# A change to a kernel

A Trainium2 kernel in Tile for eight cores. Each change is traced through the code before it is run; then its result is given, and at the end why.

## The inputs

From the reference program:

~~~python
kernel_name = 'mk_adj_resnorm_d2_adj_512_871908'
def setup_float32(seed: int = 0):
    np.random.seed(seed)
    _w = jnp.asarray
    def _rec_inputs():
        import jax
        import jax.numpy as jnp
        _gk = jax.random.key(0)
        x = -0.001547 + 1.001 * jax.random.normal(jax.random.fold_in(_gk, 1), (128, 128, 512), jnp.float32)
        _a = jax.random.bernoulli(jax.random.fold_in(_gk, 2), 0.0625, (128, 128))
        _a = jnp.logical_or(_a, jnp.swapaxes(_a, -1, -2))
        _a = jnp.logical_or(_a, jnp.eye(128, dtype=bool))
        _af = _a.astype(jnp.float32)
        _af = _af * jax.random.uniform(jax.random.fold_in(_gk, 3), (128, 128), jnp.float32, 0.05, 0.237401)
        adj = _af
        return x, adj
    x, adj = _rec_inputs()
    def _L0_gnn_setup():
        import jax, jax.numpy as jnp
        import numpy as np
        key = jax.random.key(0)
        k1, k2, k3, k4 = jax.random.split(key, 4)
        B, D, N = (4, 128, 512)
        scale = 1.0 / np.sqrt(2 * D)
        x = jax.random.normal(k1, (B, D, N), dtype=jnp.float32)
        W1 = jax.random.normal(k2, (D, D), dtype=jnp.float32) * scale
        W2 = jax.random.normal(k3, (D, D), dtype=jnp.float32) * scale
        b = jax.random.normal(k4, (D,), dtype=jnp.float32) * scale
        return {'x': x, 'W1': W1, 'W2': W2, 'b': b}
    _L0_gnn_all = _L0_gnn_setup()
    _L0_gnn_in = {k: v for k, v in _L0_gnn_all.items() if k in ('b', )}
    del _L0_gnn_all
    def _L1_gnn_setup():
        import jax, jax.numpy as jnp
        import numpy as np
        B, N, D, H = (16, 1025, 512, 8)
        LN_EPS = 1e-05
        def _make_mask(key, n):
            n_proto = n - 1
            adj = jax.random.bernoulli(key, 0.03, (n_proto, n_proto)).astype(jnp.float32)
            adj = jnp.clip(adj + adj.T + jnp.eye(n_proto, dtype=jnp.float32), 0.0, 1.0)
            mask = jnp.zeros((n, n), dtype=jnp.float32)
            mask = mask.at[0, :].set(1.0).at[:, 0].set(1.0)
            mask = mask.at[1:, 1:].set(adj)
            return mask
        key = jax.random.key(0)
        ks = jax.random.split(key, 7)
        s = 1.0 / np.sqrt(D)
        return {'x': jax.random.normal(ks[0], (B, N, D), dtype=jnp.float32), 'w_qkv': jax.random.uniform(ks[1], (D, 3 * D), dtype=jnp.float32, minval=-s, maxval=s), 'w_proj': jax.random.uniform(ks[2], (D, D), dtype=jnp.float32, minval=-s, maxval=s), 'b_proj': jnp.zeros((D,), dtype=jnp.float32), 'ln_gamma': jnp.ones((D,), dtype=jnp.float32), 'ln_beta': jnp.zeros((D,), dtype=jnp.float32), 'attn_mask': _make_mask(ks[3], N)}
    _L1_gnn_all = _L1_gnn_setup()
    _L1_gnn_in = {k: v for k, v in _L1_gnn_all.items() if k in ('w_qkv', 'w_proj', 'b_proj', 'ln_gamma', 'ln_beta', )}
    del _L1_gnn_all
    return {
        "x": x,
        "adj": adj,
        "L0_gnn_b": _L0_gnn_in["b"],
        "L1_gnn_w_qkv": _L1_gnn_in["w_qkv"],
        "L1_gnn_w_proj": _L1_gnn_in["w_proj"],
        "L1_gnn_b_proj": _L1_gnn_in["b_proj"],
        "L1_gnn_ln_gamma": _L1_gnn_in["ln_gamma"],
        "L1_gnn_ln_beta": _L1_gnn_in["ln_beta"],
    }
def setup_inputs():
    return {k: jnp.asarray(v).astype(jnp.bfloat16) for k, v in setup_float32(0).items()}
~~~

## The kernel

This version passes the check below.

~~~python
from concourse import bass, mybir
from concourse.libnrt import PhysicalAddress, get_dma_mask_from_physical, logical_to_physical_core_id
BF = mybir.dt.bfloat16
F32 = mybir.dt.float32
ALU = mybir.AluOpType
ACTF = mybir.ActivationFunctionType
AX = mybir.AxisListType
PSUM = mybir.dt.float32
N_ARMS = 128
NB = 16
EPS = 1e-5
CHUNKS = [4, 4, 4, 2, 1, 1]
def input_shard_spec():
    return {"x": (("core_a", "core_b", "hbm"), None, None)}
def route(arm, frm, to):
    base = arm.logical - arm.logical % 8
    node = arm.pa.node_id % 2
    s = logical_to_physical_core_id(base + frm, node)
    t = logical_to_physical_core_id(base + to, node)
    return PhysicalAddress.from_phys(t), get_dma_mask_from_physical(s, t)
def kernel(tc, ins, outs):
    from contextlib import ExitStack
    nc = tc.nc
    out = outs[0]
    ET = mybir.EngineType
    x = ins["x"]
    with ExitStack() as es:
        cpool = es.enter_context(tc.sbuf_pool(name="const", bufs=1))
        rpool = es.enter_context(tc.sbuf_pool(name="recv", bufs=1))
        sb = es.enter_context(tc.sbuf_pool(name="sb", bufs=2))
        sm = es.enter_context(tc.sbuf_pool(name="sm", bufs=4))
        pmm = es.enter_context(tc.psum_pool(name="pmm", bufs=4))
        patt = es.enter_context(tc.psum_pool(name="patt", bufs=2))
        dpool = es.enter_context(tc.tile_pool(name="dram", bufs=1, space=bass.MemoryType.DRAM))
        recv = [
            (dpool.tile([7, 128, n, 512], BF, name=f"recv{c}") if c < 2
             else rpool.tile([128, 7, n, 512], BF, name=f"recv{c}"))
            for c, n in enumerate(CHUNKS)
        ]
        def slot(c, q):
            return recv[c][q] if c < 2 else recv[c][:, q]
        outt = [rpool.tile([128, n, 512], BF, name=f"outt{c}") for c, n in enumerate(CHUNKS)]
        cc = es.enter_context(
            tc.collective(replica_groups=[list(range(8))], shared_outs=[t[:] for t in recv], sems=len(CHUNKS))
        )
        adj = cpool.tile([128, 128], BF, name="adj")
        nc.sync.dma_start(out=adj[:], in_=ins["adj"][:, :])
        xg = []
        for g in range(4):
            t = cpool.tile([128, 4, 512], BF, name=f"x{g}")
            xg.append(t)
        for b in range(4):
            nc.sync.dma_start(out=xg[0][:, b], in_=x[b])
        wqkv = [cpool.tile([128, 1536], BF, name=f"wqkv{k}") for k in range(4)]
        wpr = cpool.tile([128, 4, 512], BF, name="wpr")
        for k in range(4):
            nc.scalar.dma_start(out=wqkv[k][:], in_=ins["L1_gnn_w_qkv"][128 * k:128 * (k + 1), :])
        bvec = cpool.tile([128, 1], BF, name="bvec")
        nc.gpsimd.dma_start(out=bvec[:], in_=ins["L0_gnn_b"].rearrange("(p o) -> p o", o=1))
        for g in range(1, 4):
            nc.sync.dma_start(out=xg[g][:], in_=x[4 * g:4 * g + 4].rearrange("b p f -> p b f"))
        nc.sync.dma_start(out=wpr[:], in_=ins["L1_gnn_w_proj"].rearrange("(k p) n -> p k n", p=128))
        rows = cpool.tile([128, 3, 512], BF, name="rows")
        for i, nm in enumerate(["L1_gnn_b_proj", "L1_gnn_ln_gamma", "L1_gnn_ln_beta"]):
            nc.sync.dma_start(out=rows[:, i], in_=ins[nm].rearrange("(o n) -> o n", o=1).to_broadcast([128, 512]))
        gam, bet = rows[:, 1], rows[:, 2]
        ident = cpool.tile([128, 128], BF, name="ident")
        nc.gpsimd.memset(ident[:], 1.0)
        nc.gpsimd.affine_select(
            out=ident[:], in_=ident[:], compare_op=ALU.is_equal, fill=0.0, base=0,
            pattern=[[-1, 128]], channel_multiplier=1)
        mhalf = cpool.tile([128, 4], F32, name="mhalf")
        nc.gpsimd.memset(mhalf[:], -0.5)
        adjT_ps = pmm.tile([128, 128], BF, name="mm")
        nc.tensor.transpose(adjT_ps[:], adj[:], ident[:])
        adjT = cpool.tile([128, 128], BF, name="adjT")
        nc.vector.tensor_copy(adjT[:], adjT_ps[:])
        negm = cpool.tile([128, 128], BF, name="negm")
        nc.vector.tensor_scalar(negm[:], adj[:], 0.0, -1e30, op0=ALU.is_equal, op1=ALU.mult)
        bigT = cpool.tile([128, 128], BF, name="bigT")
        nc.vector.tensor_scalar(bigT[:], adjT[:], 0.0, 3e38, op0=ALU.not_equal, op1=ALU.mult)
        sel = cpool.tile([128, 4, 128], BF, name="sel")
        seld = cpool.tile([128, 64], BF, name="seld")
        nc.vector.tensor_tensor(seld[:], ident[:, 0:64], ident[:, 64:128], op=ALU.add)
        nc.vector.tensor_copy(sel[:], seld[:, 0:4].unsqueeze(2).to_broadcast([128, 4, 128]))
        NV = 6
        vaug = [cpool.tile([128, 8, 65], BF, name=f"vaug{i}") for i in range(NV)]
        nmx = [cpool.tile([128, 2, 64], BF, name=f"nmx{i}") for i in range(2)]
        for t in vaug:
            nc.gpsimd.memset(t[:, :, 64:65], 1.0)
        for t in nmx:
            nc.gpsimd.memset(t[:], 0.0)
        bcen = cpool.tile([128, 512], BF, name="bcen")
        wpc = cpool.tile([128, 4, 512], BF, name="wpc")
        def proj_weights():
            ws = cpool.tile([128, 5], F32, name="ws")
            nc.vector.tensor_reduce(ws[:, 0:4], wpr[:], axis=AX.X, op=ALU.add)
            nc.vector.tensor_reduce(ws[:, 4:5], rows[:, 0], axis=AX.X, op=ALU.add)
            wm = cpool.tile([128, 5], F32, name="wm")
            nc.vector.tensor_scalar(wm[:], ws[:], -1.0 / 512, None, op0=ALU.mult)
            for k in range(4):
                nc.vector.tensor_scalar(wpc[:, k], wpr[:, k], wm[:, k:k + 1], None, op0=ALU.add)
            nc.vector.tensor_scalar(bcen[:], rows[:, 0], wm[:, 4:5], None, op0=ALU.add)
        tl0 = cpool.tile([128, NB], F32, name="tl0")
        mv = cpool.tile([128, NB, 2], F32, name="mv")
        r1 = cpool.tile([128, NB], F32, name="r1")
        nb1 = cpool.tile([128, NB], F32, name="nb1")
        x1 = [cpool.tile([128, 4, 512], BF, name=f"x1_{g}") for g in range(4)]
        def l0(b):
            a = pmm.tile([128, 512], F32, name="mm")
            nc.tensor.matmul(a[:], lhsT=adjT[:], rhs=xg[b // 4][:, b % 4], start=True, stop=True)
            nc.vector.tensor_reduce(tl0[:, b:b + 1], a[:], axis=AX.X, op=ALU.max)
            st = sm.tile([128, 6], F32, name="st")
            nc.vector.bn_stats(st[:], xg[b // 4][:, b % 4])
            nc.vector.bn_aggr(mv[:, b], st[:])
        def ln1(b0, n):
            s = slice(b0, b0 + n)
            e = nc.vector
            t = sm.tile([128, 4], F32, name="t")
            e.tensor_scalar(t[:, :n], tl0[:, s], bvec[:], 0.0, op0=ALU.add, op1=ALU.max)
            my = sm.tile([128, 4], F32, name="my")
            e.tensor_tensor(my[:, :n], mv[:, s, 0], t[:, :n], op=ALU.add)
            ve = sm.tile([128, 4], F32, name="ve")
            nc.gpsimd.tensor_scalar(ve[:, :n], mv[:, s, 1], EPS, None, op0=ALU.add)
            nc.gpsimd.tensor_tensor(r1[:, s], ve[:, :n], mhalf[:, :n], op=ALU.pow)
            dm = sm.tile([128, 4], F32, name="dm")
            e.tensor_tensor(dm[:, :n], t[:, :n], my[:, :n], op=ALU.subtract)
            e.tensor_tensor(nb1[:, s], dm[:, :n], r1[:, s], op=ALU.mult)
        x1T = {}
        def norm1(b, eng):
            if eng == "act":
                nc.scalar.activation(x1[b // 4][:, b % 4], xg[b // 4][:, b % 4], ACTF.Identity,
                                     bias=nb1[:, b:b + 1], scale=r1[:, b:b + 1])
            else:
                e = nc.vector if eng == "dve" else nc.gpsimd
                e.tensor_scalar(x1[b // 4][:, b % 4], xg[b // 4][:, b % 4], r1[:, b:b + 1], nb1[:, b:b + 1],
                                op0=ALU.mult, op1=ALU.add)
        def xpose(b):
            g = b // 4
            if b % 4 == 0:
                x1T[g] = sb.tile([128, 4, 512], BF, name="x1T")
            p = pmm.tile([128, 4, 128], BF, name="mm")
            for k in range(4):
                nc.tensor.transpose(p[:, k], x1[g][:, b % 4, 128 * k:128 * k + 128], ident[:])
            nc.scalar.copy(x1T[g][:, :, 128 * (b % 4):128 * (b % 4) + 128], p[:])
        qT, kT = {}, {}
        def qk(g, ot):
            if ot == 0:
                qT[g] = sb.tile([128, 4, 512], BF, name="qT")
                kT[g] = sb.tile([128, 4, 512], BF, name="kT")
            p = pmm.tile([128, 512], F32, name="mm")
            j = ot // 2
            col = (0 if ot % 2 == 0 else 512) + 128 * j
            for k in range(4):
                nc.tensor.matmul(p[:], lhsT=wqkv[k][:, col:col + 128], rhs=x1T[g][:, k], start=(k == 0), stop=(k == 3))
            if ot % 2 == 0:
                nc.scalar.activation(qT[g][:, j], p[:], ACTF.Copy, scale=0.125)
            else:
                nc.scalar.copy(kT[g][:, j], p[:])
        def vmm(b):
            g, i = b // 4, b % 4
            p = pmm.tile([128, 8, 64], F32, name="mm")
            for k in range(4):
                nc.tensor.matmul(p[:], lhsT=x1T[g][:, k, 128 * i:128 * i + 128], rhs=wqkv[k][:, 1024:1536],
                                 start=(k == 0), stop=(k == 3))
            nc.scalar.copy(vaug[b % NV][:, :, 0:64], p[:])
        nmT, PT, osb = {}, {}, {}
        def scores(b):
            g, i = b // 4, b % 4
            tok = slice(128 * i, 128 * i + 128)
            s = patt.tile([128, 2, 4, 128], F32, name="att")
            for e in range(2):
                nc.tensor.matmul(s[:, e], lhsT=ident[:], rhs=negm[:].unsqueeze(1).to_broadcast([128, 4, 128]),
                                 start=True, stop=False)
            for j in range(4):
                for e in range(2):
                    r = slice(64 * e, 64 * e + 64)
                    nc.tensor.matmul(s[:, e, j], lhsT=qT[g][r, j, tok], rhs=kT[g][r, j, tok], start=False, stop=(j == 3))
            m = nmx[b % 2]
            nc.vector.tensor_reduce(m[:, :, 0:4], s[:], axis=AX.X, op=ALU.max, negate=True)
            p = pmm.tile([128, 128], BF, name="mm")
            nc.tensor.transpose(p[:], m[:].rearrange("p a b -> p (a b)"), ident[:])
            nmT[b] = sm.tile([128, 128], BF, name="nmT")
            nc.vector.tensor_copy(nmT[b][:], p[:])
        def scoresT(b):
            g, i = b // 4, b % 4
            tok = slice(128 * i, 128 * i + 128)
            s = patt.tile([128, 2, 4, 128], F32, name="att")
            for j in range(4):
                for e in range(2):
                    r = slice(64 * e, 64 * e + 64)
                    nc.tensor.matmul(s[:, e, j], lhsT=kT[g][r, j, tok], rhs=qT[g][r, j, tok], start=True, stop=False)
                    nc.tensor.matmul(s[:, e, j], lhsT=sel[r, j], rhs=nmT[b][r, :], start=False, stop=True)
            pe = sb.tile([128, 8, 128], BF, name="pe")
            nc.scalar.activation(pe[:], s[:].rearrange("p a j n -> p (a j) n"), ACTF.Exp)
            PT[b] = sb.tile([128, 8, 128], BF, name="PT")
            nc.vector.tensor_tensor(PT[b][:], pe[:], bigT[:].unsqueeze(1).to_broadcast([128, 8, 128]), op=ALU.min)
        def av(b):
            o = patt.tile([128, 2, 512], F32, name="att")
            ov = o[:, :, 0:260].rearrange("p a (j d) -> p a j d", d=65)
            for j in range(4):
                for e in range(2):
                    nc.tensor.matmul(ov[:, e, j], lhsT=PT[b][:, 4 * e + j], rhs=vaug[b % NV][:, 2 * j + e],
                                     start=True, stop=True)
            rc = sm.tile([128, 2, 4], F32, name="rc")
            nc.vector.reciprocal(rc[:], ov[:, :, :, 64])
            osb[b] = sb.tile([128, 4, 2, 64], BF, name="osb")
            nc.vector.tensor_tensor(osb[b][:].rearrange("p j a d -> p a j d"), ov[:, :, :, 0:64],
                                    rc[:].unsqueeze(3).to_broadcast([128, 2, 4, 64]), op=ALU.mult)
        oT, oc = {}, {}
        def otr(b):
            p = pmm.tile([128, 4, 128], BF, name="mm")
            for k in range(4):
                nc.tensor.transpose(p[:, k], osb[b][:, k].rearrange("p a d -> p (a d)"), ident[:])
            oT[b] = sb.tile([128, 4, 128], BF, name="oT")
            nc.scalar.copy(oT[b][:], p[:])
        def proj(b):
            p = pmm.tile([128, 512], F32, name="mm")
            for k in range(4):
                nc.tensor.matmul(p[:], lhsT=oT[b][:, k], rhs=wpc[:, k], start=(k == 0), stop=(k == 3))
            oc[b] = sb.tile([128, 512], BF, name="oc")
            nc.vector.tensor_tensor(oc[b][:], p[:], bcen[:], op=ALU.add)
        def fin(b):
            junk = sb.tile([128, 512], BF, name="junk")
            ss = sm.tile([128, 1], F32, name="ss")
            nc.scalar.activation(junk[:], oc[b][:], ACTF.Square, accum_out=ss[:])
            v2 = sm.tile([128, 1], F32, name="v2")
            nc.gpsimd.tensor_scalar(v2[:], ss[:], 1.0 / 512, EPS, op0=ALU.mult, op1=ALU.add)
            r2 = sm.tile([128, 1], F32, name="r2")
            nc.gpsimd.tensor_tensor(r2[:], v2[:], mhalf[:, 0:1], op=ALU.pow)
            u = sb.tile([128, 512], BF, name="u")
            nc.gpsimd.tensor_tensor(u[:], x1[b // 4][:, b % 4], bet, op=ALU.add)
            w = sb.tile([128, 512], BF, name="w")
            nc.vector.tensor_scalar(w[:], gam, r2[:], 1.0, op0=ALU.mult, op1=ALU.add)
            pr = sb.tile([128, 512], BF, name="pr")
            nc.vector.tensor_tensor(pr[:], oc[b][:], w[:], op=ALU.mult)
            z = sb.tile([128, 512], BF, name="z")
            nc.vector.tensor_tensor(z[:], pr[:], u[:], op=ALU.add)
            st = sm.tile([128, 6], F32, name="st2")
            nc.vector.bn_stats(st[:], z[:])
            mz = sm.tile([128, 2], F32, name="mz")
            nc.vector.bn_aggr(mz[:], st[:])
            vz = sm.tile([128, 1], F32, name="vz")
            nc.gpsimd.tensor_scalar(vz[:], mz[:, 1:2], EPS, None, op0=ALU.add)
            rz = sm.tile([128, 1], F32, name="rz")
            nc.gpsimd.tensor_tensor(rz[:], vz[:], mhalf[:, 0:1], op=ALU.pow)
            c, i = where[b]
            nc.gpsimd.tensor_scalar(outt[c][:, i], z[:], mz[:, 0:1], rz[:], op0=ALU.subtract, op1=ALU.mult)
            if i == CHUNKS[c] - 1:
                send(c, b - i)
        where = {}
        for c, n in enumerate(CHUNKS):
            for i in range(n):
                where[len(where)] = (c, i)
        def send(c, b0):
            n = CHUNKS[c]
            s = cc.sems[c]
            for arm in tc.SwitchCoreId(engines=[ET.Pool, ET.SP], n=N_ARMS):
                r = arm.logical % 8
                if r == 0:
                    tot = sum(bin(route(arm, q, 0)[1]).count("1") for q in range(1, 8))
                    if c == 0:
                        cc.wait_entry_barrier(synchronizes=[t[:] for t in recv])
                    nc.sync.dma_start(out=out[b0:b0 + n].rearrange("b p f -> p b f"), in_=outt[c][:])
                    cc.wait_inc(s, tot, acquire=[recv[c][:]])
                    for q in range(1, 8):
                        nc.sync.dma_start(
                            out=out[16 * q + b0:16 * q + b0 + n].rearrange("b p f -> p b f"), in_=slot(c, q - 1))
                else:
                    t, m = route(arm, r, 0)
                    cc.remote_dma(slot(c, r - 1), outt[c][:], remote_sem=s, pid=t.pnc, routing_id=t.rid,
                                  dma_engine_mask=m)
        for b in range(4):
            l0(b)
        ln1(0, 4)
        for b in range(4):
            norm1(b, ["dve", "act", "pool", "dve"][b])
            xpose(b)
        proj_weights()
        for ot in range(8):
            qk(0, ot)
            if ot < 4:
                l0(4 + ot)
        ln1(4, 4)
        for b in range(4, 8):
            norm1(b, "pool")
            xpose(b)
        for b in range(8, 16):
            l0(b)
        ln1(8, 4)
        ln1(12, 4)
        for i in range(-1, NB + 1):
            n = i + 1
            g1 = n // 4 + 1
            if n < NB:
                scores(n)
                if g1 < 4:
                    qk(g1, 2 * (n % 4))
            if 0 <= i < NB:
                otr(i)
            if n < NB:
                vmm(n)
                scoresT(n)
                if n + 8 < NB:
                    norm1(n + 8, "pool")
            if 0 <= i < NB:
                proj(i)
            if n < NB:
                if g1 < 4:
                    qk(g1, 2 * (n % 4) + 1)
                if n + 8 < NB:
                    xpose(n + 8)
                av(n)
            if 0 <= i < NB:
                fin(i)
~~~

## The check

Each version is built for the chip and then run in the instruction-level simulator with its race detector on. The run must end, and the outputs must be finite and agree with the reference within bounds. A version can fail by a data race, a semaphore race, a deadlock, NaN or inf, wrong values, a read of memory that it has not written, or a refusal by the build. The simulator fills memory that was never written with NaN and refuses most reads of bytes that still belong to an earlier tile. Tile gives a tile its slot at its first write; tiles of one tag take their slots in the order in which the code first writes them, while other ready work may be reordered; a deadlock over slots is found when the kernel is built.

## Change 1, to the kernel above

~~~diff
--- before.py
+++ after.py
@@ -51,12 +51,12 @@
             xg.append(t)
         for b in range(4):
             nc.sync.dma_start(out=xg[0][:, b], in_=x[b])
+        bvec = cpool.tile([128, 1], BF, name="bvec")
+        nc.sync.dma_start(out=bvec[:], in_=ins["L0_gnn_b"].rearrange("(p o) -> p o", o=1))
         wqkv = [cpool.tile([128, 1536], BF, name=f"wqkv{k}") for k in range(4)]
         wpr = cpool.tile([128, 4, 512], BF, name="wpr")
         for k in range(4):
-            nc.scalar.dma_start(out=wqkv[k][:], in_=ins["L1_gnn_w_qkv"][128 * k:128 * (k + 1), :])
-        bvec = cpool.tile([128, 1], BF, name="bvec")
-        nc.gpsimd.dma_start(out=bvec[:], in_=ins["L0_gnn_b"].rearrange("(p o) -> p o", o=1))
+            nc.sync.dma_start(out=wqkv[k][:], in_=ins["L1_gnn_w_qkv"][128 * k:128 * (k + 1), :])
         for g in range(1, 4):
             nc.sync.dma_start(out=xg[g][:], in_=x[4 * g:4 * g + 4].rearrange("b p f -> p b f"))
         nc.sync.dma_start(out=wpr[:], in_=ins["L1_gnn_w_proj"].rearrange("(k p) n -> p k n", p=128))
@@ -165,23 +165,26 @@
                                  start=(k == 0), stop=(k == 3))
             nc.scalar.copy(vaug[b % NV][:, :, 0:64], p[:])
         nmT, PT, osb = {}, {}, {}
+        S = {}
+        def smask(b):
+            S[b] = patt.tile([128, 2, 4, 128], F32, name="att")
+            for e in range(2):
+                nc.tensor.matmul(S[b][:, e], lhsT=ident[:], rhs=negm[:].unsqueeze(1).to_broadcast([128, 4, 128]),
+                                 start=True, stop=False)
         def scores(b):
             g, i = b // 4, b % 4
             tok = slice(128 * i, 128 * i + 128)
-            s = patt.tile([128, 2, 4, 128], F32, name="att")
-            for e in range(2):
-                nc.tensor.matmul(s[:, e], lhsT=ident[:], rhs=negm[:].unsqueeze(1).to_broadcast([128, 4, 128]),
-                                 start=True, stop=False)
+            s = S[b]
             for j in range(4):
                 for e in range(2):
                     r = slice(64 * e, 64 * e + 64)
                     nc.tensor.matmul(s[:, e, j], lhsT=qT[g][r, j, tok], rhs=kT[g][r, j, tok], start=False, stop=(j == 3))
-            m = nmx[b % 2]
-            nc.vector.tensor_reduce(m[:, :, 0:4], s[:], axis=AX.X, op=ALU.max, negate=True)
+            nc.vector.tensor_reduce(nmx[b % 2][:, :, 0:4], s[:], axis=AX.X, op=ALU.max, negate=True)
+        def nmtr(b):
             p = pmm.tile([128, 128], BF, name="mm")
-            nc.tensor.transpose(p[:], m[:].rearrange("p a b -> p (a b)"), ident[:])
+            nc.tensor.transpose(p[:], nmx[b % 2][:].rearrange("p a b -> p (a b)"), ident[:])
             nmT[b] = sm.tile([128, 128], BF, name="nmT")
-            nc.vector.tensor_copy(nmT[b][:], p[:])
+            nc.scalar.copy(nmT[b][:], p[:])
         def scoresT(b):
             g, i = b // 4, b % 4
             tok = slice(128 * i, 128 * i + 128)
@@ -231,7 +234,7 @@
             u = sb.tile([128, 512], BF, name="u")
             nc.gpsimd.tensor_tensor(u[:], x1[b // 4][:, b % 4], bet, op=ALU.add)
             w = sb.tile([128, 512], BF, name="w")
-            nc.vector.tensor_scalar(w[:], gam, r2[:], 1.0, op0=ALU.mult, op1=ALU.add)
+            nc.gpsimd.tensor_scalar(w[:], gam, r2[:], 1.0, op0=ALU.mult, op1=ALU.add)
             pr = sb.tile([128, 512], BF, name="pr")
             nc.vector.tensor_tensor(pr[:], oc[b][:], w[:], op=ALU.mult)
             z = sb.tile([128, 512], BF, name="z")
@@ -245,7 +248,9 @@
             rz = sm.tile([128, 1], F32, name="rz")
             nc.gpsimd.tensor_tensor(rz[:], vz[:], mhalf[:, 0:1], op=ALU.pow)
             c, i = where[b]
-            nc.gpsimd.tensor_scalar(outt[c][:, i], z[:], mz[:, 0:1], rz[:], op0=ALU.subtract, op1=ALU.mult)
+            nz = sm.tile([128, 1], F32, name="nz")
+            nc.vector.tensor_scalar(nz[:], mz[:, 0:1], rz[:], -1.0, op0=ALU.mult, op1=ALU.mult)
+            nc.scalar.activation(outt[c][:, i], z[:], ACTF.Identity, bias=nz[:], scale=rz[:])
             if i == CHUNKS[c] - 1:
                 send(c, b - i)
         where = {}
@@ -270,46 +275,55 @@
                     t, m = route(arm, r, 0)
                     cc.remote_dma(slot(c, r - 1), outt[c][:], remote_sem=s, pid=t.pnc, routing_id=t.rid,
                                   dma_engine_mask=m)
-        for b in range(4):
-            l0(b)
-        ln1(0, 4)
-        for b in range(4):
-            norm1(b, ["dve", "act", "pool", "dve"][b])
-            xpose(b)
-        proj_weights()
-        for ot in range(8):
-            qk(0, ot)
-            if ot < 4:
-                l0(4 + ot)
-        ln1(4, 4)
-        for b in range(4, 8):
-            norm1(b, "pool")
-            xpose(b)
-        for b in range(8, 16):
-            l0(b)
-        ln1(8, 4)
-        ln1(12, 4)
-        for i in range(-1, NB + 1):
-            n = i + 1
-            g1 = n // 4 + 1
-            if n < NB:
-                scores(n)
-                if g1 < 4:
+        with tc.manual_schedule(engines={ET.PE}):
+            for b in range(4):
+                l0(b)
+                ln1(b, 1)
+                norm1(b, ["dve", "act"][b % 2])
+            for b in range(4):
+                xpose(b)
+            proj_weights()
+            for ot in range(8):
+                qk(0, ot)
+                if ot < 4:
+                    l0(4 + ot)
+            ln1(4, 4)
+            vmm(0)
+            smask(0)
+            scores(0)
+            for b in range(4, 8):
+                norm1(b, "pool")
+            for b in range(8, 16):
+                l0(b)
+            nmtr(0)
+            for b in range(4, 8):
+                xpose(b)
+            ln1(8, 4)
+            ln1(12, 4)
+            for n in range(0, NB + 1):
+                g1 = n // 4 + 1
+                if n + 1 < NB:
+                    smask(n + 1)
+                if n < NB:
+                    scoresT(n)
+                if n + 1 < NB:
+                    scores(n + 1)
+                if n < NB and g1 < 4:
                     qk(g1, 2 * (n % 4))
-            if 0 <= i < NB:
-                otr(i)
-            if n < NB:
-                vmm(n)
-                scoresT(n)
-                if n + 8 < NB:
-                    norm1(n + 8, "pool")
-            if 0 <= i < NB:
-                proj(i)
-            if n < NB:
-                if g1 < 4:
-                    qk(g1, 2 * (n % 4) + 1)
-                if n + 8 < NB:
-                    xpose(n + 8)
-                av(n)
-            if 0 <= i < NB:
-                fin(i)
+                if n >= 1:
+                    otr(n - 1)
+                if n + 1 < NB:
+                    vmm(n + 1)
+                    nmtr(n + 1)
+                if n >= 1:
+                    proj(n - 1)
+                if n < NB:
+                    if n + 8 < NB:
+                        norm1(n + 8, "pool")
+                    av(n)
+                    if g1 < 4:
+                        qk(g1, 2 * (n % 4) + 1)
+                    if n + 8 < NB:
+                        xpose(n + 8)
+                if n >= 1:
+                    fin(n - 1)
~~~

### Trace

1. Hunks in order.
- Loads: `bvec` and the `wqkv` loads move to `nc.sync`. Destinations are unchanged.
- `scores` is split three ways. `smask(b)` takes the `patt` tile and writes the mask, `scores(b)` accumulates and reduces into `nmx[b % 2]`, and `nmtr(b)` transposes through `pmm` tag `mm`. The `nmT` copy moves to ScalarE.
- `fin`: `w` moves to GpSimd. The final scaling becomes `nz` (new `sm` tag) on VectorE plus an Identity activation into `outt`.
- Driver: everything sits under `tc.manual_schedule(engines={ET.PE})`. `ln1(b, 1)` is called per batch, and `scores` now runs one iteration ahead as `scores(n + 1)`.

2. Loads. Each destination keeps its name, shape and dtype. `bvec` is written before `ln1` reads it, and each `wqkv[k]` before `qk`. Plain copies on the SP queue are legal, and Tile supplies the waits. Closed.

3. PSUM space. A `patt` tile is 2·4·128·4 = 4096 B, two banks; two slots make 4 banks. `pmm` has 4 slots of one bank each. The total is 8 of 8, as before.

4. Does splitting the mask from the scores break accumulation? `smask` writes `S[b][:, e]`, 512 fp32, which is exactly one bank, with `start=True`. `scores` then adds with `start=False`. Between them comes `scoresT(n)`, which uses `start=True` and clears has-written bits. The Trainium skill's PSUM page limits that clearing to the bank that holds the output and the quadrants written. `scoresT(n)` owns the other `patt` slot, so the mask's bits survive. Closed by `s = patt.tile([128, 2, 4, 128], F32, name="att")` being a separate live tile.

5. Do two `patt` slots deadlock under the fixed PE order?
- Before the loop: `smask(0)`, `scores(0)`. The reduce into `nmx[0]` frees that slot.
- n=0: `smask(1)` takes one slot and `scoresT(0)` the other. `scores(1)` uses the already held S[1]. `av(0)` waits for the reduce of S[1] or the Exp of batch 0, both of which depend only on PE work already issued.
- n=1: `smask(2)` takes the slot left free. `scoresT(1)` waits for the VectorE reads of `av(0)`, or uses another freed slot.
- A middle trip repeats this. At n=15 there is no `smask`, and n=16 runs only `otr`, `proj` and `fin`.
No cycle appears.

6. `x1T` has two slots. `xpose(8)` at the end of n=0 opens `x1T[2]`, whose ScalarE copy needs `x1T[0]` released. The remaining readers are `vmm(2)` at n=1 and `vmm(3)` at n=2. `xpose(8)` and `xpose(9)` therefore hold two of four `mm` slots until `vmm(3)` has read. Two slots remain for the other `mm` tiles, and ScalarE is not in the manual engine set, so its other copies can pass. Then `xpose(12)` at n=4 opens `x1T[3]`, with `vmm(6)` and `vmm(7)` at n=5 and 6; again two slots are held. No cycle.

7. Small operands.
- `nz` is `mean * rz * -1`: both scalars are legal, and `rz` is written just above. The activation then gives `z*rz - mean*rz`, equal to the old `(z - mean)*rz`.
- `w` on GpSimd reads SBUF only. The `nmT` copy on ScalarE reads PSUM bf16 and writes SBUF.
- `ln1(b, 1)` uses column `b` only, and `t[:, :1]` slices agree in shape.
- `nmx[b % 2]`: `nmtr(n+1)` follows `scores(n+1)`, and the next write to the same buffer is by `scores(n+3)`. Columns 4 to 63 keep their zeros from the memset.
These close.

8. `vaug`: `vmm(0)` runs before the loop and `vmm(n+1)` at n, always before `av(n+1)`. There are six buffers, so batch b+6 overwrites batch b well after `av(b)`. Closed.

9. `qT`/`kT`: does every writer precede the read now that `scores` runs one ahead? `scores(b)` loops `for j in range(4)` and reads `qT[g][r, j, tok]` and `kT[g][r, j, tok]`, with `g = b // 4`. The writer `qk(g, ot)` has `j = ot // 2`; even `ot` writes `qT[g][:, j]` and odd writes `kT[g][:, j]`. Group 0 is complete before the loop, by `for ot in range(8): qk(0, ot)`. Group 1 is built with `g1 = n // 4 + 1`:
- n=0: `qk(1, 0)`, `qk(1, 1)`, so j=0.
- n=1: `qk(1, 2)`, `qk(1, 3)`, so j=1.
- n=2: `qk(1, 4)`, `qk(1, 5)`, so j=2.
- n=3: the code order is `smask(4)`, `scoresT(3)`, `scores(4)`, then `qk(1, 6)`, and after `av(3)`, `qk(1, 7)`.

`scores(4)` has g=1, tok 0:128, and reads `qT[1][r, 3, 0:128]` and `kT[1][r, 3, 0:128]`. Their only writers, `qk(1, 6)` and `qk(1, 7)`, come later in the same trip.

10. Can reordering rescue it? Tile derives read-after-write edges from writes already traced. When `scores(4)` is traced, no write to column block j=3 of these tiles exists, so the later ScalarE writes get only a write-after-read edge behind that read. The PE list is also held in code order. The read therefore precedes the write on every schedule.

11. What do those bytes hold? `qT` and `kT` each have two `sb` slots. `qT[0]`, `kT[0]` hold the first; `qT[1]`, `kT[1]` take the second, whose j=3 block nothing has written. The simulator has NaN there. The matmul at j=3 in `scores(4)` thus consumes never-written bytes, and NaN would follow into `s`, `nmx[0]` and the output of batch 4.

12. The old order differs: with n = i + 1, `scores(4)` came at n=4, after the whole n=3 trip containing both `qk(1, 6)` and `qk(1, 7)`. The same fault recurs in the new code at n=7 for group 2 and n=11 for group 3, where the block would hold group 0's or group 1's old values.

13. Sends: `send` still follows the last `outt[c]` write, now by ScalarE, in code order; the semaphore counts are unchanged. How the core switch behaves inside the manual block is not shown; nothing printed makes it fail.

14. Ranking. No deadlock or build refusal was found ahead of the read in step 9, which is certain and first met at `scores(4)`. NaN is its consequence, so an unwritten read is forecast, with a NaN report as the nearest alternative.

Verdict before the run: it reads memory that it has not written, or goes out of bounds (chance of passing: 3 in 100).

### Result

The version read memory that it had not written, or went out of bounds.

~~~text
concourse.bass_interp.WorkerFailure: Worker process crashed during simulation: 1 (exit code 1), 2 (exit code 1), 3 (exit code 1), 4 (exit code 1), 5 (exit code 1), 6 (exit code 1), 7 (exit code 1), 8 (exit code 1)
Worker 1 raised RuntimeError: Attempt to read data for sbuf tensor qT_542 (id: 106) accessed memory that's uninitialized
(The other workers' errors are in this exception's `raised`, and on stderr.)
~~~

## Trying a fix

Step 9 found it: Worker 1's uninitialized `qT_542` fits `scores(4)` reading `qT[1]` at j=3 before `qk(1, 6)`. A repair that leaves each `qk` and `scores` call in its trip must put both `qk` calls of a trip before `scores(n + 1)`; this also mends `kT` and the trips n=7 and n=11.

~~~diff
--- before.py
+++ after.py
@@ -307,8 +307,9 @@
                 if n < NB:
                     scoresT(n)
+                if n < NB and g1 < 4:
+                    qk(g1, 2 * (n % 4))
+                    qk(g1, 2 * (n % 4) + 1)
                 if n + 1 < NB:
                     scores(n + 1)
-                if n < NB and g1 < 4:
-                    qk(g1, 2 * (n % 4))
                 if n >= 1:
                     otr(n - 1)
@@ -322,6 +323,4 @@
                         norm1(n + 8, "pool")
                     av(n)
-                    if g1 < 4:
-                        qk(g1, 2 * (n % 4) + 1)
                     if n + 8 < NB:
                         xpose(n + 8)
~~~

Blocks j=0 to 3 of each new group are now written before its first `scores`. `x1T[g1]` is complete by then, and the last `scoresT` of the group whose `qT` and `kT` slots are reused is already issued. At n=2 two `mm` slots are held by `xpose(8)` and `xpose(9)`; the two `qk` tiles fit the other two and drain through ScalarE. No tile or `patt` request is added. The main doubt is the core switch inside the manual block. Chance of passing: 87 in 100.

The patched version passed the check.

The run confirms that the order of `qk` and `scores` was the fault and that the core switch builds and runs inside the manual block; the patched version was not run on a chip. It cures the fault. With each `qk` and `scores` call left in its trip, the cause's "must put both `qk` calls of a trip before `scores(n + 1)`" holds only at n=3, 7 and 11. In the other nine trips with `qk` the patch orders more than the fault needs: the first `qk` call no longer stands between `scores(n + 1)` and `av(n)`, nor the second after `av(n)`.

## Why change 1 failed

Tile orders a read only behind writes already traced, so each block that `scores` reads needs its writer earlier in the code. Before the change, `scores(n)` opened trip n, one trip after the group's last two `qk` calls, and that gap protected the block.

On a chip too, by the code, batch 4's `scores` would use stale SBUF bytes (not run).

The trace in hindsight. The forecast was right, by the right cause. Steps 9 and 10 decided it, and they hold.

Step 12 holds by the code, "group 0's or group 1's old values" included: with two slots group 2 reuses group 0's and group 3 group 1's. The failing run stopped before those reads, so their values were not seen.

The result confirms the uninitialized read over a NaN report. Step 13 left the core switch inside the manual block open; the patched version keeps it there and passes in the simulator.

To carry over. When a software pipeline moves a consumer one trip earlier, recompute the trip on which each block it reads is produced, especially the last block of a group at the group boundary. Then either place the producers ahead of the consumer within that trip, or move them a trip earlier, together with any of their own inputs that would otherwise come too late.
